# A change to a kernel

A Trainium2 kernel in raw Bass. Each change is traced through the code before it is run; then its result is given, and at the end why.

## The inputs

From the reference program:

~~~python
kernel_name = 'mk_gnn_preln_d4_gnn_r32_f04e7c'
~~~

The reference program's inputs, by name, type and shape:

~~~text
x: float32 [3125, 256]
src: int32 [50000]
dst: int32 [50000]
edge_attr_64: float32 [50000, 64]
edge_type_8: int32 [50000]
edge_weight: float32 [50000]
L0_gnn_weight: float32 [8, 256, 256]
L0_gnn_h_bias: float32 [256]
L0_gnn_loop_weight: float32 [256, 256]
L1_gnn_W1_self: float32 [256, 512]
L1_gnn_W1_neigh: float32 [256, 512]
L1_gnn_b1: float32 [512]
L1_gnn_W2_pool: float32 [512, 512]
L1_gnn_b2_pool: float32 [512]
L1_gnn_W2_self: float32 [512, 512]
L1_gnn_W2_neigh: float32 [512, 512]
L1_gnn_b2: float32 [512]
L1_gnn_W3_neigh: float32 [512, 512]
L1_gnn_b3: float32 [512]
L1_gnn_W4_self: float32 [512, 512]
L1_gnn_W4_neigh: float32 [512, 512]
L1_gnn_b4: float32 [512]
L1_gnn_W_fc: float32 [512, 256]
L1_gnn_b_fc: float32 [256]
L2_gnn_weight: float32 [256, 256]
L3_gnn_weight: float32 [320, 256]
L3_gnn_bias: float32 [256]
~~~

## The kernel

This version passes the check below. Parts that the changes do not touch are left out, as marked.

~~~python
from contextlib import ExitStack
import numpy as np
import concourse.bass as bass
from concourse import mybir
F32 = mybir.dt.float32
BF16 = mybir.dt.bfloat16
I32 = mybir.dt.int32
ALU = mybir.AluOpType
ACT = mybir.ActivationFunctionType
P = 128
UN = 5
def build_gnn(nc, x_in, src_in, dst_in, attr_in, type_in, weight_in,
              w0_in, b0_in, loop_in,
              w1s_in, w1n_in, b1_in, wp_in, bp_in, w2s_in, w2n_in, b2_in, w3_in, b3_in,
              w4s_in, w4n_in, b4_in, wfc_in, bfc_in, wl2_in, wl3_in, bl3_in, out):
    N, D = x_in.shape
    (E,) = src_in.shape
    R = w0_in.shape[0]
    HID = w1s_in.shape[1]
    DE = attr_in.shape[1]
    T = 5 * (-(-N // (P * 5)))
    NP = T * P
    TI = T // UN
    CAP = 41
    SPW = 32
    GB = 8
    ROUNDS = 2 * GB * (-(-(E // P + T) // (2 * GB)))
    RI = ROUNDS // (2 * GB)
    RC = ROUNDS + CAP
    EP = max(p for p in range(1, P + 1) if E % p == 0)
    EC = E // EP
    HC = 40
    HS = EC // HC
    assert EC % HC == 0 and HS % 2 == 0
    ZROW = NP
    REC = 3 * SPW + 3
    SPILLS = T + -(-E // SPW)
    KD, KH = D // P, HID // P
    EPS = 1e-5
    HALF = float(np.float32(0.5) ** np.float32(0.5))
    SLOTS2 = [u % 2 for u in range(UN)]
    USES = [3, 2]
    with ExitStack() as ctx:
        def sb(name, shape, dt=F32):
            return ctx.enter_context(nc.sbuf_tensor(name, shape, dt))
        def sem(name):
            return ctx.enter_context(nc.semaphore(name))
        def sems(prefix, names):
            return {n: sem(f"{prefix}_{n}") for n in names.split()}
        def dram(name, shape, dt=F32):
            return nc.dram_tensor(name, shape, dt)
# ... lines 52 to 65 left out
        acc = sb("acc", [P, T * HID])
        H = sb("H", [P, T, HID])
        G = sb("G", [P, GB, HID])
        attr_sum = sb("attr_sum", [P, T, DE])
        idx = sb("idx", [P, 2, RC], I32)
        wt = sb("wt", [P, RC])
        round_tile = sb("round_tile", [1, RC], I32)
        wreg = sb("wreg", [P, 3 * KH * HID])
        tile_in = sb("tile_in", [P, 2, HID])
        tile_T = sb("tile_T", [P, 2, HID])
        stats = sb("stats", [P, T, 6])
        mv = sb("mv", [P, T, 2])
        std = sb("std", [P, T])
        rstd = sb("rstd", [P, T])
        nmr = sb("nmr", [P, T])
        recs = sb("recs", [P, T, 3], I32)
        node_of = sb("node_of", [P, T], I32)
        degf = sb("degf", [P, T])
        startf = sb("startf", [P, T])
        outdeg = sb("outdeg", [P, T])
        win_at = sb("win_at", [P, T], I32)
        attr_at = sb("attr_at", [P, T], I32)
        attr_lo = sb("attr_lo", [P, T])
        attr_hi = sb("attr_hi", [P, T])
        attr_atf = sb("attr_atf", [P, T])
        pool_at2 = sb("pool_at2", [P, 1], I32)
        ones_row = sb("ones_row", [1, P])
        rdeg = sb("rdeg", [P, T])
        rdeg1 = sb("rdeg1", [P, T])
        norm_in = sb("norm_in", [P, T])
        norm_out = sb("norm_out", [P, T])
# ... lines 97 to 102 left out
        ident = sb("ident", [P, P])
# ... lines 104 to 122 left out
        ps_T = [ctx.enter_context(nc.psum_tensor(f"ps_T{i}", [P, HID], F32)) for i in range(2)]
        ps_o = [ctx.enter_context(nc.psum_tensor(f"ps_o{i}", [P, HID], F32)) for i in range(5)]
        ps_m = ctx.enter_context(nc.psum_tensor("ps_m", [P, HID], F32))
        acc512 = acc[:, :].rearrange("p (t f) -> p t f", t=T)
        acc256 = acc[:, 0:T * D].rearrange("p (t f) -> p t f", t=T)
        POOL_AT = [*range(3 * UN, 5 * UN), *range(2 * UN), 13, 14, 10, 11, 12]
# ... lines 129 to 135 left out
        wl2 = wreg[:, 0:KD * D].rearrange("p (k n) -> p k n", k=KD)
# ... lines 137 to 139 left out
        UPPER = T * D
# ... lines 141 to 164 left out
        def fold_buf(i):
            a = KH * D + i * KH * HID
            return Hflat[:, a:a + KH * HID].rearrange("p (k n) -> p k n", k=KH)
        f_left, f_leftT, f_F, f_M, f_S = [fold_buf(i) for i in range(5)]
        f_row = Hflat[0:1, KH * D + 5 * KH * HID:KH * D + 5 * KH * HID + 2 * HID].rearrange("p (a n) -> p a n", a=2)
        f_bias = tile_in[:, :, :].rearrange("p s f -> p (s f)").rearrange("p (a k n) -> p a k n", a=2, k=KH)
        f_bcol = stats[:, 0:4, 0:4]
        ld = sems("ld", "edges x zero_x w0 loopw zero tail rec keys nodes x2 l2 l3")
        pr = sems("pr", "const hot hist sums carry key turned pos placed nodes norm x flat out_counts out_stored out_in norm_in")
        win_in = [sem(f"win_in{i}") for i in range(TI)]
        spb = sems("spb", "run dve window stored")
        ea = sems("ea", "at in step sum dve load window")
        fo = sems("fo", "turned lhs done out left right bias bcol")
        made = "in turned lhs mm"
        L = {"t0": sems("t0", f"{made} out kept sent0 sent1"), "tm": sems("tm", "out kept"),
             "thp": sems("thp", f"{made} out kept"), "tv": sems("tv", f"{made} out"),
             "tg": sems("tg", "out"),
             "t2": sems("t2", f"{made} out"), "t3": sems("t3", "out"), "ro": sems("ro", f"{made} kept out")}
        SENDERS = "tm thp tv tg t2 t3 ro".split()
        sent = [sem(f"sent{u}") for u in range(UN)]
        gather_in = [[sem(f"gather_in{h}_{u}") for u in range(GB)] for h in range(2)]
        rows_in = [sem(f"rows_in{h}") for h in range(2)]
        acc_done = sem("acc_done")
        SPL = [sems(f"spl{n}", "dve load row") for n in range(7)]
        dve_chain = sem("dve_chain")
        act_chain = sem("act_chain")
        ln_var = sem("ln_var")
        ln_std = sem("ln_std")
        ln_ready = sem("ln_ready")
        whole = sem("whole")
        PER_PASS = GB + ROUNDS
        MARKS = 24
        mark = sb("mark", [1, MARKS])
        HOT0 = 3
        SPB_AT, SPB_PER = 2, 13
        EA_AT, EA_PER = 2, 9
        FOLD = [(w4s_in, [(f_wfc, f_F, 0, D)]),
# ... lines 202 to 207 left out
        FOLD_BIAS = {1: ((2, 3), [biasA]), 4: ((0, 1), [biasC, biasB])}
        FOLDED = sum(v.shape[0] // P * len(outs) for v, outs in FOLD) + 3
        class Chain:
            def __init__(self, eng, s):
                self.eng, self.sem, self.base, self.n = eng, s, 0, 0
            def __call__(self, ins):
                ins.then_inc(self.sem, 1)
                self.n += 1
            def sync(self):
                self.eng.wait_ge(self.sem, self.base + self.n)
            def link(self, ins):
                self(ins)
                self.sync()
        def w(eng, s, v):
            if not isinstance(v, int) or v > 0:
                eng.wait_ge(s, v)
        def apart(eng):
            eng.nop(nofuse=True)
        def loop(eng, n, body, chain=None, first=0, head=1, tail=0):
            start = chain.n if chain else 0
            for i in range(first, first + head):
                body(i)
            done = chain.n if chain else 0
            per = (done - start) // head if chain else 0
            at = first + head
            if n - tail > at:
                with eng.Fori(at, n - tail) as i:
                    if chain:
                        chain.base, chain.n = (i - at) * per + done, 0
                    body(i)
                    if chain:
                        assert chain.n == per
                if chain:
                    chain.base, chain.n = 0, done + (n - tail - at) * per
            for i in range(n - tail, n):
                body(i)
        def is_last(i, u):
            return isinstance(i, int) and i == TI - 1 and u == UN - 1
        def previous(i, u):
            return (i, u - 1) if u else (i - 1, UN - 1)
        def following(i, u):
            return (i, u + 1) if u + 1 < UN else (i + 1, 0)
        def with_next(now, ahead=None, before=None):
            def body(i):
                for u in range(UN):
                    more = not is_last(i, u)
                    j, v = following(i, u)
                    if before and more:
                        before(j, v)
                    if ahead and more and v:
                        ahead(j, v)
                    now(i, u)
                    if ahead and more and not v:
                        ahead(j, v)
            return body
        def slot_sent(eng, ph, i, u):
            if not (isinstance(i, int) and i == 0):
                eng.wait_ge(sent[u], 16 * (SENDERS.index(ph) * TI + i))
        def lag(u):
            return 1 if u == 0 else 2
        def gathered(wide, h, u):
            return G[:, u, 0:HID] if wide == HID else G[:, u, h * D:(h + 1) * D]
        def slot_uses(i, u):
            if isinstance(i, int) and i == 0:
                return u
            return (i - 1) * USES[u % 2] + u // 2 + (UN if u % 2 == 0 else 0)
        block = ctx.enter_context(nc.Block())
        @block.sync
        def _(sp):
# ... lines 277 to 280 left out
            FT = N // P
# ... lines 282 to 307 left out
            def row_numbers(n):
                kind = 1 if n == 0 else 0
                def body(i):
                    for h in range(2):
                        for u in range(GB):
                            w(sp, gather_in[h][u], (n * RI + i) * 16)
                        sp.dma_start(slot_idx[:, h, :], idx[:, kind, bass.ds(i * 2 * GB + h * GB, GB)])\
                            .then_inc(rows_in[h], 16)
                loop(sp, RI, body)
# ... lines 317 to 330 left out
        def _(po):
# ... lines 332 to 379 left out
            def scatter(ph, table, width, rows=None, **bound):
                for t in range(T):
                    po.wait_ge(L[ph]["out"], t + 1)
                    po.indirect_dma_start(out=table, out_offset=bass.IndirectOffsetOnAxis(ap=node_of[:, t:t + 1], axis=0),
                                          in_=rows(t) if rows else G[:, t % UN, 0:width], in_offset=None, **bound).then_inc(sent[t % UN], 16)
                for u in range(UN):
                    po.wait_ge(sent[u], 16 * TI * (SENDERS.index(ph) + 1))
            def gathers(n, table, width):
# ... lines 388 to 391 left out
                            po.tensor_copy(pool_at2[:, :], attr_at[:, bass.ds(i - 1, 1)]).then_inc(ea["at"], 1)
# ... lines 393 to 409 left out
                S = SPL[n]
# ... lines 411 to 421 left out
            def spill_attributes():
                with po.If(q_total):
                    with po.Fori(0, q_total) as q:
                        po.wait_ge(ea["dve"], q * EA_PER + 1)
                        po.dma_start(sp_rec[:, :], spill[bass.ds(q, 1), :, :].rearrange("q p c -> p (q c)"))\
                            .then_inc(ea["load"], 16)
                        po.wait_ge(ea["dve"], q * EA_PER + 1 + EA_AT)
                        apart(po)
                        po.indirect_dma_start(out=sp_attr, out_offset=None, in_=attr_row,
                                              in_offset=bass.IndirectOffsetOnAxis(ap=sp_at[:, :], axis=1))\
                            .then_inc(ea["window"], 16)
# ... lines 433 to 448 left out
        def _(act):
            ch = Chain(act, act_chain)
            def roots(n):
                act.wait_ge(ln_var, n + 1)
                act.activation(std[:, :], std[:, :], ACT.Sqrt).then_inc(ln_std, 1)
            def tile_turned(i, u, per=1):
                T_, s = i * UN + u, u % 2
                w(act, S["mm"], (T_ + 1 - lag(u)) * per)
                act.wait_ge(S["turned"], T_ + 1)
                act.activation(tile_T[:, s, :], ps_T[s][:, :], ACT.Copy).then_inc(S["lhs"], 1)
            def folded_in(n, tile):
                last = act.value_load(ends[0:1, bass.ds(tile, 1)], min_val=1, max_val=ROUNDS)
                act.wait_ge(acc_done, n * PER_PASS + GB + last)
                apart(act)
            def spilled(n):
                with act.If(act_q_total):
                    act.wait_ge(whole, n + 1)
            roots(0)
            S = L["t0"]
            act.wait_ge(ln_ready, 1)
            def go_in(i, u, tile=None, ago=None):
                T_ = i * UN + u if tile is None else tile
                w(act, S["turned"], T_ + 1 - (ago or lag(u)))
                apart(act)
                act.activation(tile_in[:, u % 2, 0:D], x[:, T_, :], ACT.Relu, bias=nmr[:, bass.ds(T_, 1)],
                               scale=rstd[:, bass.ds(T_, 1)]).then_inc(S["in"], 1)
            def turned0(i, u, tile=None, ago=None):
                T_ = i * UN + u if tile is None else tile
                w(act, S["mm"], (T_ + 1 - (ago or lag(u))) * 5)
                act.wait_ge(S["turned"], T_ + 1)
                act.activation(tile_T[:, u % 2, 0:D], ps_T[u % 2][:, 0:D], ACT.Copy).then_inc(S["lhs"], 1)
            def rows_out(i, u, tile=None):
                T_ = i * UN + u if tile is None else tile
# ... lines 482 to 492 left out
            def first_tiles(t):
                go_in(0, 0, t, 1)
                turned0(0, 0, t, 1)
                rows_out(0, 0, t)
# ... lines 497 to 510 left out
            for n, (v, outs) in enumerate(FOLD):
                rows = v.shape[0]
                if n:
                    act.wait_ge(fo["turned"], turned)
                act.dma_start(f_left[:, 0:rows // P, :], v.rearrange("(m p) k -> p m k", p=P)).then_inc(fo["left"], 16)
                for k in range(KH):
                    act.wait_ge(fo["turned"], turned + 1)
                    if n and k == 0:
                        act.wait_ge(fo["done"], done)
                    act.activation(f_leftT[:, k, 0:rows], ps_T[k % 2][:, 0:rows], ACT.Copy).then_inc(fo["lhs"], 1)
                    turned += 1
                for (_, dest, lo, width) in outs:
                    for m in range(rows // P):
                        done += 1
                        act.wait_ge(fo["done"], done)
                        act.activation(dest[:, m, lo:lo + width], ps_o[m][:, 0:width], ACT.Copy).then_inc(fo["out"], 1)
                if n in FOLD_BIAS:
                    pair, dests = FOLD_BIAS[n]
                    if n == 4:
                        act.wait_ge(fo["turned"], turned)
                    act.wait_ge(fo["bias"], 16 * 6)
                    for a, b in enumerate(pair):
                        for k in range(KH):
# ... lines 534 to 537 left out
                    for dest in dests:
                        done += 1
                        act.wait_ge(fo["done"], done)
                        act.activation(dest[:, :], ps_m[:, :], ACT.Copy).then_inc(fo["out"], 1)
            act_q_total = act.value_load(small_i[0:1, 3, 0:1], min_val=0, max_val=SPILLS)
            roots(1)
            S = L["tm"]
            act.wait_ge(ln_ready, 2)
            def rows_h(i):
                for u in range(UN):
                    T_ = i * UN + u
                    slot_sent(act, "tm", i, u)
                    apart(act)
                    act.activation(G[:, u, 0:D], x[:, T_, :], ACT.Relu, bias=nmr[:, bass.ds(T_, 1)],
                                   scale=rstd[:, bass.ds(T_, 1)]).then_inc(S["out"], 1)
                    act.activation(H[:, T_, 0:D], x[:, T_, :], ACT.Relu, bias=nmr[:, bass.ds(T_, 1)],
                                   scale=rstd[:, bass.ds(T_, 1)]).then_inc(S["kept"], 1)
            loop(act, TI, rows_h)
            act.wait_ge(S["kept"], T)
            S = L["thp"]
            spilled(1)
            def pool_in(i, u):
                T_, s = i * UN + u, u % 2
                folded_in(1, T_)
                w(act, S["turned"], T_ + 1 - lag(u))
                apart(act)
                act.activation(tile_in[:, s, 0:D], H[:, T_, 0:D], ACT.Copy).then_inc(S["in"], 1)
                act.activation(tile_in[:, s, D:2 * D], acc256[:, T_, :], ACT.Identity, scale=rdeg[:, bass.ds(T_, 1)])\
                    .then_inc(S["in"], 1)
            def pool_turned(i, u):
                tile_turned(i, u, 2)
            def pool_out(i, u):
                T_, bank = i * UN + u, 2 * (u % 2)
                act.wait_ge(S["mm"], 2 * T_ + 1)
                at = POOL_AT[T_] if isinstance(i, int) else T_ - 2 * UN
                apart(act)
                act.activation(acc512[:, at, :], ps_o[bank][:, :], ACT.Relu).then_inc(S["out"], 1)
                act.wait_ge(S["mm"], 2 * T_ + 2)
                apart(act)
                act.activation(H[:, T_, :], ps_o[bank + 1][:, :], ACT.Copy).then_inc(S["kept"], 1)
            pool_in(0, 0)
            pool_turned(0, 0)
            loop(act, TI, with_next(pool_out, pool_turned, pool_in), head=2, tail=1)
            act.wait_ge(S["kept"], T)
            S = L["tv"]
            spilled(2)
            def max_tile(i, u):
                T_, s = i * UN + u, u % 2
                folded_in(2, T_)
                w(act, S["turned"], T_ + 1 - lag(u))
                apart(act)
                act.activation(tile_in[:, s, :], acc512[:, T_, :], ACT.Copy).then_inc(S["in"], 1)
                tile_turned(i, u)
                act.wait_ge(S["mm"], T_ + 1)
                apart(act)
                act.activation(H[:, T_, :], ps_o[u][:, :], ACT.Copy).then_inc(S["out"], 1)
            loop(act, TI, with_next(max_tile))
            roots(2)
            S = L["t2"]
            act.wait_ge(ln_ready, 3)
            def in2(i, u):
                T_ = i * UN + u
                w(act, S["turned"], T_ + 1 - lag(u))
                apart(act)
                act.activation(tile_in[:, u % 2, 0:D], x[:, T_, :], ACT.Relu, bias=nmr[:, bass.ds(T_, 1)],
                               scale=rstd[:, bass.ds(T_, 1)]).then_inc(S["in"], 1)
            def out2(i, u):
                if isinstance(i, int) and i == 0 and u == 0:
                    return
                i, u = previous(i, u)
                slot_sent(act, "t2", i, u)
                act.wait_ge(S["mm"], i * UN + u + 1)
                act.activation(G[:, u, 0:D], ps_o[u][:, 0:D], ACT.Copy).then_inc(S["out"], 1)
            in2(0, 0)
            loop(act, TI, with_next(out2, before=in2), tail=1)
            out2(TI, 0)
            act.wait_ge(pr["norm"], 1)
            act.activation(normtmp[:, :, :], normtmp[:, :, :], ACT.Sqrt).then_inc(pr["norm"], 1)
            roots(3)
            S = L["t3"]
            act.wait_ge(ln_ready, 4)
            def rows3(i):
                for u in range(UN):
                    T_ = i * UN + u
                    slot_sent(act, "t3", i, u)
                    apart(act)
                    act.activation(G[:, u, 0:D], x[:, T_, :], ACT.Relu, bias=nmr[:, bass.ds(T_, 1)],
                                   scale=rstd[:, bass.ds(T_, 1)]).then_inc(S["out"], 1)
            loop(act, TI, rows3)
            S = L["ro"]
            act.wait_ge(pr["norm_in"], 1)
            spilled(6)
            def last_tile(i, u):
                T_, s = i * UN + u, u % 2
                folded_in(6, T_)
                w(act, S["turned"], T_ + 1 - lag(u))
                apart(act)
                act.activation(tile_in[:, s, 0:D], acc256[:, T_, :], ACT.Identity, scale=norm_in[:, bass.ds(T_, 1)])\
                    .then_inc(S["in"], 1)
                act.activation(tile_in[:, s, D:D + DE], attr_sum[:, T_, :], ACT.Identity, scale=norm_in[:, bass.ds(T_, 1)])\
                    .then_inc(S["in"], 1)
                w(act, S["mm"], T_ + 1 - lag(u))
                act.wait_ge(S["turned"], T_ + 1)
                act.activation(tile_T[:, s, 0:D], ps_T[s][:, 0:D], ACT.Copy).then_inc(S["lhs"], 1)
                act.activation(tile_T[0:DE, s, D:D + P], ps_T[s][0:DE, D:D + P], ACT.Copy).then_inc(S["lhs"], 1)
                act.wait_ge(S["mm"], T_ + 1)
                apart(act)
                act.activation(acc256[:, T_, :], ps_o[u][:, 0:D], ACT.Relu).then_inc(S["kept"], 1)
            loop(act, TI, with_next(last_tile))
        @block.tensor
        def _(pe):
            pe.wait_ge(pr["const"], 8)
            def turn(S, T_, s, widths, n_in=1):
                pe.wait_ge(S["in"], (T_ + 1) * n_in)
                for k, width in enumerate(widths):
                    mm = pe.transpose(ps_T[s][0:width, k * P:(k + 1) * P], tile_in[:, s, k * P:k * P + width], ident[:, :])
                mm.then_inc(S["turned"], 1)
            def count(step, s, first):
                pe.wait_ge(pr["hot"], HOT0 + step * 2 + 2)
                for c in range(HC):
                    mm = pe.matmul(ps_m[0:T, 0:P], hi_hot[:, s, c, :], lo_hot[:, s, c, :],
                                   start=first and c == 0, stop=c == HC - 1, skip_group_check=True)
                mm.then_inc(pr["hist"], 1)
            S = L["t0"]
            def turn0(i, u, tile=None, ago=None):
                T_ = i * UN + u if tile is None else tile
                w(pe, S["lhs"], T_ + 1 - (ago or lag(u)))
                turn(S, T_, u % 2, [P] * KD)
            def multiply0(i, u, tile=None):
                T_ = i * UN + u if tile is None else tile
                s = u % 2
                pe.wait_ge(S["lhs"], T_ + 1)
                for c in range(4):
                    w(pe, S["out"], (T_ - 1) * 4 + c + 1)
# ... lines 672 to 676 left out
                for k in range(KD):
                    pe.matmul(ps_o[4][:, 0:D], tile_T[:, s, k * P:(k + 1) * P], loopw[:, k, :], start=k == 0, stop=False)
                pe.matmul(ps_o[4][:, 0:D], ident[:, :], x[:, T_, :], start=False, stop=True).then_inc(S["mm"], 1)
            def first_tiles(t):
                turn0(0, 0, t, 1)
                for s in range(2):
                    count(t * 2 + s, s, isinstance(t, int) and s == 0)
                if isinstance(t, int):
                    pe.wait_ge(ld["loopw"], 1)
                multiply0(0, 0, t)
            loop(pe, UN, first_tiles)
            pe.wait_ge(pr["sums"], 1)
            pe.matmul(ps_m[0:T, 0:2], upper, tot, start=True, stop=True).then_inc(pr["carry"], 1)
            pe.wait_ge(pr["key"], 1)
            for a, row in enumerate((0, 3, 4)):
                mm = pe.transpose(ps_m[:, P + a * 32:P + a * 32 + T], hist[:, row, :], ident[0:T, 0:T])
            mm.then_inc(pr["turned"], 1)
            turn0(1, 0)
            loop(pe, TI, with_next(multiply0, before=turn0), first=1, tail=1)
            pe.wait_ge(S["out"], 4 * T)
            pe.wait_ge(S["kept"], T)
            def count_src(i):
                count(HS + i, 0, isinstance(i, int))
# ... lines 700 to 703 left out
            for n, (v, outs) in enumerate(FOLD):
                rows = v.shape[0]
                pe.wait_ge(fo["left"], 16 * (n + 1))
                for k in range(KH):
                    if turned >= 2:
                        pe.wait_ge(fo["lhs"], turned - 1)
                    for m in range(rows // P):
                        mm = pe.transpose(ps_T[k % 2][:, m * P:(m + 1) * P], f_left[:, m, k * P:(k + 1) * P], ident[:, :])
# ... lines 712 to 725 left out
                if n in FOLD_BIAS:
                    bcol += 2 * KH
                    pe.wait_ge(fo["bcol"], bcol)
                    pe.wait_ge(fo["out"], out_n)
                    def add(a, right, width, first, last=False):
                        for k in range(KH):
                            mm = pe.matmul(ps_m[:, 0:width], f_bias[:, a, k, :], right[:, k, 0:width],
                                           start=first and k == 0, stop=last and k == KH - 1, skip_group_check=True)
                        return mm
                    def add_row(r, width):
                        return pe.matmul(ps_m[:, 0:width], ones_row[:, :], f_row[0:1, r, 0:width],
                                         start=False, stop=True, skip_group_check=True)
# ... lines 738 to 742 left out
                    else:
                        add(0, f_S, HID, True)
                        add(1, f_M, HID, False, True).then_inc(fo["done"], 1)
                        out_n += 1
                        pe.wait_ge(fo["out"], out_n)
# ... lines 748 to 751 left out
            def pool_and_y():
                S = L["thp"]
                def turn_next(i, u):
                    w(pe, S["lhs"], i * UN + u + 1 - lag(u))
                    turn(S, i * UN + u, u % 2, [P] * KH, 2)
                def multiply(i, u):
                    T_, s = i * UN + u, u % 2
                    pe.wait_ge(S["lhs"], T_ + 1)
                    for bank, weights, row, free in ((2 * s, w_hp, biasB, "out"), (2 * s + 1, w_y, biasC, "kept")):
                        w(pe, S[free], T_ + 1 - lag(u))
                        for k in range(KH):
                            pe.matmul(ps_o[bank][:, :], tile_T[:, s, k * P:(k + 1) * P], weights[:, k, :],
                                      start=k == 0, stop=False)
                        pe.matmul(ps_o[bank][:, :], ones_row[:, :], row[0:1, :], start=False, stop=True).then_inc(S["mm"], 1)
                turn_next(0, 0)
                loop(pe, TI, with_next(multiply, before=turn_next), tail=1)
                pe.wait_ge(S["out"], T)
                pe.wait_ge(S["kept"], T)
            def product(ph, widths, weights, wide, lhs_per=1, n_in=1, row=None, add=None, free="out", ahead=True):
                S = L[ph]
                def turn_next(i, u):
                    w(pe, S["lhs"], (i * UN + u + 1 - lag(u)) * lhs_per)
                    turn(S, i * UN + u, u % 2, widths, n_in)
                def multiply(i, u):
                    T_, s = i * UN + u, u % 2
                    pe.wait_ge(S["lhs"], (T_ + 1) * lhs_per)
                    w(pe, S[free], T_ + 1 - UN)
                    for k, width in enumerate(widths):
                        mm = pe.matmul(ps_o[u][:, 0:wide], tile_T[0:width, s, k * P:(k + 1) * P], weights[0:width, k, :],
                                       start=k == 0, stop=row is None and add is None and k == len(widths) - 1)
                    if row is not None:
                        mm = pe.matmul(ps_o[u][:, 0:wide], ones_row[:, :], row, start=False, stop=True)
                    if add is not None:
                        mm = pe.matmul(ps_o[u][:, 0:wide], ident[:, :], add[:, T_, :], start=False, stop=True)
                    mm.then_inc(S["mm"], 1)
                def own(i, u):
                    turn_next(i, u)
                    multiply(i, u)
                if ahead:
                    turn_next(0, 0)
                    loop(pe, TI, with_next(multiply, before=turn_next), tail=1)
                else:
                    loop(pe, TI, with_next(own))
                pe.wait_ge(S[free], T)
            pe.wait_ge(fo["out"], out_n)
            pool_and_y()
            product("tv", [P] * KH, w_v, HID, add=H, ahead=False)
            pe.wait_ge(ld["l2"], 16)
            product("t2", [P] * KD, wl2, D)
            pe.wait_ge(ld["l3"], 48)
            product("ro", [P] * KD + [DE], wl3, D, lhs_per=2, n_in=2, row=biasC[0:1, 0:D], free="kept", ahead=False)
        @block.vector
        def _(ve):
            ch = Chain(ve, dve_chain)
            marks = (mark[:, k:k + 1] for k in range(MARKS))
            bc = lambda a, n: a.unsqueeze(2).to_broadcast([a.shape[0], a.shape[1], n])
            ve.wait_ge(pr["const"], 8)
            ch(ve.tensor_copy(iota_f[:, :], iota_i[:, :]))
            ch(ve.tensor_copy(part_f[:, :], part_i[:, :]))
            ch(ve.tensor_copy(iota_b, iota_i[:, :]))
            ch(ve.memset(idx[:, 0, :], ZROW))
# ... lines 813 to 825 left out
            ve.scalar_tensor_tensor(out=e3i[:, :, 1], in0=edge_i[:, 1, :], scalar=float(R), in1=edge_i[:, 2, :],
                                    op0=ALU.mult, op1=ALU.add).then_inc(pr["hot"], 1)
            ve.tensor_copy(e3[:, :, 2], edge_i[:, 3, :].bitcast(F32)).then_inc(pr["hot"], 1)
            def layer_norm(n):
                def sums(i):
                    for u in range(UN):
                        ch(ve.bn_stats(stats[:, i * UN + u, :], x[:, i * UN + u, :]))
                loop(ve, TI, sums, ch)
                ch.sync()
                for t in range(T):
                    ch(ve.bn_aggr(mv[:, t, :], stats[:, t, :]))
                ch.sync()
                ve.tensor_scalar(std[:, :], mv[:, :, 1], EPS, None, ALU.add).then_inc(ln_var, 1)
                ve.wait_ge(ln_std, n + 1)
                ch.link(ve.reciprocal(rstd[:, :], std[:, :]))
                if n == 3:
                    ch.link(ve.tensor_tensor(rstd[:, :], rstd[:, :], norm_out[:, :], ALU.mult))
                ve.scalar_tensor_tensor(out=nmr[:, :], in0=mv[:, :, 0], scalar=-1.0, in1=rstd[:, :],
                                        op0=ALU.mult, op1=ALU.mult).then_inc(ln_ready, 1)
            ve.wait_ge(ld["x"], 32)
            layer_norm(0)
            ve.wait_ge(ld["w0"], 16 * (R + 2))
            ve.tensor_scalar(loopw, loopw, HALF, None, ALU.mult).then_inc(ld["loopw"], 1)
            def hot(a, step, s):
                at = bass.ds(step * HC, HC)
                ve.tensor_tensor(lo_hot[:, s, :, :], bc(edge_b[:, 2 * a, at], P),
                                 iota_b[0:EP, :].unsqueeze(1).to_broadcast([EP, HC, P]), ALU.is_equal)\
                    .then_inc(pr["hot"], 1)
                ve.tensor_tensor(hi_hot[:, s, :, :], bc(edge_b[:, 2 * a + 1, at], T),
                                 iota_b[0:EP, 0:T].unsqueeze(1).to_broadcast([EP, HC, T]), ALU.is_equal)\
                    .then_inc(pr["hot"], 1)
            def hot_dst(i):
                for s in range(2):
                    w(ve, pr["hist"], i * 2 + s - 1)
                    hot(0, i * 2 + s, s)
# ... lines 861 to 874 left out
            ve.tensor_copy(hist[:, 4, :], hist[:, 7, :]).then_inc(pr["key"], 1)
            ve.wait_ge(pr["turned"], 1)
            for a in range(3):
                ch(ve.tensor_copy(cols[:, a, :], ps_m[:, P + a * 32:P + a * 32 + T]))
# ... lines 879 to 982 left out
            def tile_turned(S, wide, last=None):
                def step(i, u):
                    T_, s = i * UN + u, u % 2
                    w(ve, S["mm"], T_ + 1 - lag(u))
                    ve.wait_ge(S["turned"], T_ + 1)
                    ve.tensor_copy(tile_T[:, s, 0:wide], ps_T[s][:, 0:wide]).then_inc(S["lhs"], 1)
                    if last:
                        ve.tensor_copy(tile_T[0:last, s, wide:wide + P], ps_T[s][0:last, wide:wide + P]).then_inc(S["lhs"], 1)
                return step
            def rounds(n, wide, kind, beside=None, head=1, turns=RI, between=None):
                view = acc256 if wide == D else acc512
                piece = T * wide // GB
                for k in range(GB):
                    ve.memset(acc[:, k * piece:(k + 1) * piece], 0.0).then_inc(acc_done, 1)
                def fold_in(t, row, weight):
                    if kind == "weighted":
                        return ve.scalar_tensor_tensor(out=view[:, t, :], in0=row, scalar=weight, in1=view[:, t, :],
                                                       op0=ALU.mult, op1=ALU.add)
                    return ve.tensor_tensor(view[:, t, :], view[:, t, :], row, ALU.max if kind == "max" else ALU.add)
                def body(i):
                    for h in range(2):
                        first = i * 2 * GB + h * GB
                        _, tiles = nc.values_load_multi_w_load_instructions(
                            round_tile[0:1, bass.ds(first, GB)], engines=[ve.engine], min_val=0, max_val=T - 1,
                            skip_runtime_bounds_check_because="the numbers of tiles, written by this program")
                        for u in range(GB):
                            ve.wait_ge(gather_in[h][u], (n * RI + i + 1) * 16)
                            ve.wait_ge(acc_done, n * PER_PASS + GB + first + u)
                            fold_in(tiles[u], gathered(wide, h, u), wt[:, bass.ds(first + u, 1)]).then_inc(acc_done, 1)
                def body_beside(i):
                    if beside:
                        beside(i)
                    body(i)
                loop(ve, turns, body_beside, head=head)
                if between:
                    between()
                    loop(ve, RI, body, first=turns, head=0)
                ve.wait_ge(acc_done, (n + 1) * PER_PASS)
                S = SPL[n]
                ve.memset(next(marks), 0.0).then_inc(S["dve"], 1)
                with ve.If(q_total):
                    with ve.Fori(0, q_total) as q:
                        ve.wait_ge(S["load"], q * 16 + 16)
                        apart(ve)
                        t = ve.value_load(sp_rec[0:1, 3 * SPW:3 * SPW + 1], min_val=0, max_val=T - 1)
                        at = SPW if n == 0 else 0
                        with ve.Fori(0, SPW) as j:
                            m = q * SPW + j
                            ve.wait_ge(S["dve"], m * 2 + 1)
                            ve.tensor_copy(sp_idx[:, :], sp_rec[:, bass.ds(j + at, 1)]).then_inc(S["dve"], 1)
                            ve.wait_ge(S["row"], m * 16 + 16)
                            fold_in(t, G[:, 0, 0:wide], sp_rec[:, bass.ds(j + 2 * SPW, 1)].bitcast(F32))\
                                .then_inc(S["dve"], 1)
                            ve.wait_ge(S["dve"], m * 2 + 3)
                ve.memset(next(marks), 0.0).then_inc(whole, 1)
            def hot_src(i):
                ve.wait_ge(pr["hist"], HS + i)
                hot(1, i, 0)
            def bias_and_counts():
                ve.wait_ge(ld["x2"], 16)
                ch.link(ve.tensor_tensor(x[:, :, :], x[:, :, :], biasA[:, 0:D].unsqueeze(1).to_broadcast([P, T, D]), ALU.add))
                ve.wait_ge(pr["hist"], 2 * HS)
                ve.tensor_copy(src_counts, ps_m[0:T, 0:P]).then_inc(pr["out_counts"], 1)
            rounds(0, D, "sum", hot_src, turns=HS, between=bias_and_counts)
            x2 = x[:, :, :].rearrange("p t f -> p (t f)")
# ... lines 1048 to 1050 left out
            def attributes(i):
                if isinstance(i, int) and i < 2:
                    return
                st = Chain(ve, ea["step"])
                st.base = (i - 2) * 3
                at = bass.ds(i - 2, 1)
                st.link(ve.tensor_scalar(mask[:, 0, :], iota_f[:, 0:CAP], attr_lo[:, at], None, ALU.is_ge))
                st.link(ve.scalar_tensor_tensor(out=mask[:, 1, :], in0=iota_f[:, 0:CAP], scalar=attr_hi[:, at],
                                                in1=mask[:, 0, :], op0=ALU.is_lt, op1=ALU.mult))
                ve.wait_ge(ea["in"], (i - 1) * 16)
                av = attr_win.rearrange("p (j f) -> p j f", f=DE)
                st.link(ve.tensor_tensor(av, av, bc(mask[:, 1:2, :].rearrange("p a j -> p (a j)"), DE), ALU.mult))
                ve.tensor_reduce(attr_sum[:, i - 2, :], attr_win.rearrange("p (j f) -> p f j", f=DE),
                                 mybir.AxisListType.X, ALU.add).then_inc(ea["sum"], 1)
            def spill_attributes():
                ve.wait_ge(ea["sum"], T)
                ve.memset(next(marks), 0.0).then_inc(ea["dve"], 1)
                with ve.If(q_total):
                    with ve.Fori(0, q_total) as q:
                        sc = Chain(ve, ea["dve"])
                        sc.base = q * EA_PER + 1
                        ve.wait_ge(ea["load"], q * 16 + 16)
                        apart(ve)
                        t = ve.value_load(sp_rec[0:1, 3 * SPW:3 * SPW + 1], min_val=0, max_val=T - 1)
                        sc.link(ve.tensor_scalar(sp_f[:, 2:3], sp_rec[:, 3 * SPW + 1:3 * SPW + 2], float(E - SPW), None, ALU.min))
                        sc(ve.tensor_scalar(sp_at[:, :], sp_f[:, 2:3], float(DE), None, ALU.mult))
                        assert sc.n == EA_AT
                        sc.link(ve.tensor_tensor(sp_f[:, 3:4], sp_rec[:, 3 * SPW + 1:3 * SPW + 2], sp_f[:, 2:3], ALU.subtract))
                        sc(ve.tensor_tensor(sp_f[:, 0:1], sp_f[:, 3:4], sp_rec[:, 3 * SPW + 2:3 * SPW + 3], ALU.add))
                        sc.link(ve.tensor_scalar(sp_m[:, 0, :], iota_f[:, 0:SPW], sp_f[:, 3:4], None, ALU.is_ge))
                        sc.link(ve.scalar_tensor_tensor(out=sp_m[:, 1, :], in0=iota_f[:, 0:SPW], scalar=sp_f[:, 0:1],
                                                        in1=sp_m[:, 0, :], op0=ALU.is_lt, op1=ALU.mult))
                        ve.wait_ge(ea["window"], q * 16 + 16)
                        av = sp_attr.rearrange("p (j f) -> p j f", f=DE)
                        sc.link(ve.tensor_tensor(av, av, bc(sp_m[:, 1:2, :].rearrange("p a j -> p (a j)"), DE), ALU.mult))
                        sc.link(ve.tensor_reduce(sp_sum[:, :], sp_attr.rearrange("p (j f) -> p f j", f=DE),
                                                 mybir.AxisListType.X, ALU.add))
                        sc.link(ve.tensor_tensor(attr_sum[:, t, :], attr_sum[:, t, :], sp_sum[:, :], ALU.add))
                        assert sc.n == EA_PER
# ... lines 1090 to 1092 left out
            for u in range(UN):
                ve.wait_ge(sent[u], 16 * TI * (SENDERS.index("thp") + 1))
            rounds(2, HID, "max")
            ve.wait_ge(L["tv"]["in"], T)
# ... lines 1097 to 1099 left out
            def g_rows(i):
                for u in range(UN):
                    T_ = i * UN + u
                    ch.link(ve.tensor_tensor(H[:, T_, D:2 * D], H[:, T_, D:2 * D], acc512[:, T_, D:2 * D], ALU.add))
                    slot_sent(ve, "tg", i, u)
                    ve.scalar_tensor_tensor(out=G[:, u, 0:D], in0=H[:, T_, D:2 * D], scalar=rdeg1[:, bass.ds(T_, 1)],
                                            in1=biasA[:, D:2 * D], op0=ALU.mult, op1=ALU.add).then_inc(L["tg"]["out"], 1)
            loop(ve, TI, g_rows, ch)
            ch.link(ve.tensor_tensor(H[:, :, 0:D], H[:, :, 0:D], acc512[:, :, 0:D], ALU.add))
            ch.link(ve.tensor_tensor(H[:, :, 0:D], H[:, :, 0:D], bc(rdeg1[:, :], D), ALU.mult))
            ch.link(ve.tensor_tensor(x[:, :, :], x[:, :, :], H[:, :, 0:D], ALU.add))
            rounds(4, D, "sum", attributes, head=2)
            for i in range(RI, T + 2):
                attributes(i)
            spill_attributes()
            ch.link(ve.tensor_tensor(acc256, acc256, bc(rdeg[:, :], D), ALU.mult))
            ch.link(ve.tensor_tensor(x2, x2, acc2, ALU.add))
            layer_norm(2)
            S = L["t2"]
            loop(ve, TI, with_next(tile_turned(S, D)))
            ve.wait_ge(pr["out_in"], 16 * T)
            ve.tensor_scalar(normtmp[:, 1, :], outdeg[:, :], 1.0, None, ALU.max).then_inc(pr["norm"], 1)
            rounds(5, D, "weighted")
            ve.wait_ge(pr["norm"], 2)
            ve.reciprocal(norm_in[:, :], normtmp[:, 0, :]).then_inc(pr["norm_in"], 1)
            ch(ve.reciprocal(norm_out[:, :], normtmp[:, 1, :]))
            ch.link(ve.scalar_tensor_tensor(out=x2, in0=acc2, scalar=0.0, in1=x2, op0=ALU.max, op1=ALU.add))
            layer_norm(3)
            rounds(6, D, "sum")
            for t in range(T):
                ve.wait_ge(L["ro"]["kept"], t + 1)
                ve.tensor_tensor(acc256[:, t, :], acc256[:, t, :], x[:, t, :], ALU.add).then_inc(L["ro"]["out"], 1)
_INS = ['x', 'src', 'dst', 'edge_attr_64', 'edge_type_8', 'edge_weight',
        'L0_gnn_weight', 'L0_gnn_h_bias', 'L0_gnn_loop_weight',
        'L1_gnn_W1_self', 'L1_gnn_W1_neigh', 'L1_gnn_b1', 'L1_gnn_W2_pool', 'L1_gnn_b2_pool',
        'L1_gnn_W2_self', 'L1_gnn_W2_neigh', 'L1_gnn_b2', 'L1_gnn_W3_neigh', 'L1_gnn_b3',
        'L1_gnn_W4_self', 'L1_gnn_W4_neigh', 'L1_gnn_b4', 'L1_gnn_W_fc', 'L1_gnn_b_fc',
        'L2_gnn_weight', 'L3_gnn_weight', 'L3_gnn_bias']
def kernel(**inputs):
    import concourse.bacc as _bacc
# ... lines 1140 to 1143 left out
    for name in _INS:
        a = np.ascontiguousarray(inputs[name])
        arrays[f"in_{name}_dram"] = a
        args.append(nc.dram_tensor(f"in_{name}_dram", a.shape, _mybir.dt.from_np(a.dtype), kind="ExternalInput").ap())
    args.append(nc.dram_tensor("out_0_dram", arrays["in_x_dram"].shape, F32, kind="ExternalOutput").ap())
# ... lines 1149 to 1152 left out
~~~

## The check

Each version is built for the chip and then run in the instruction-level simulator with its race detector on. The run must end, and the outputs must be finite and agree with the reference within bounds. A version can fail by a data race, a semaphore race, a deadlock, NaN or inf, wrong values, a read of memory that it has not written, or a refusal by the build. The simulator fills memory that was never written with NaN and refuses most reads of bytes that still belong to an earlier tile. The race detector takes semaphore waits and drains, with what follows from them, as order. Queue order serves between TensorE's matmuls and transposes, except in the row-tile case below; on another engine it does not order a compute instruction's write after an earlier compute instruction's read, whatever the distance. It also counts as data races, when nothing orders them, two engines on one PSUM bank and 32-partition quadrant, reads included; two matmuls from different row tiles of one tiling mode into one bank and quadrant; and two Pool instructions in which different Q7 cores both read or both write the same 16 partitions, the cores being counted from each operand's start partition. A wait on an engine's compute instruction covers its earlier compute instructions. Most reads of SBUF or PSUM bytes last written under another tensor's name are refused, padding included.

## Change 1, to the kernel above

~~~diff
--- before.py
+++ after.py
@@ -78,6 +78,9 @@
         std = sb("std", [P, T])
         rstd = sb("rstd", [P, T])
         nmr = sb("nmr", [P, T])
+        row_sum = sb("row_sum", [P, T])
+        neg_mean = sb("neg_mean", [P, T])
+        squares = sb("squares", [P, T])
         recs = sb("recs", [P, T, 3], I32)
         node_of = sb("node_of", [P, T], I32)
         degf = sb("degf", [P, T])
@@ -179,7 +182,8 @@
         L = {"t0": sems("t0", f"{made} out kept sent0 sent1"), "tm": sems("tm", "out kept"),
              "thp": sems("thp", f"{made} out kept"), "tv": sems("tv", f"{made} out"),
              "tg": sems("tg", "out"),
-             "t2": sems("t2", f"{made} out"), "t3": sems("t3", "out"), "ro": sems("ro", f"{made} kept out")}
+             "t2": sems("t2", f"in added moments centred turned lhs mm kept out"),
+             "t3": sems("t3", "in added moments kept out"), "ro": sems("ro", f"{made} kept out")}
         SENDERS = "tm thp tv tg t2 t3 ro".split()
         sent = [sem(f"sent{u}") for u in range(UN)]
         gather_in = [[sem(f"gather_in{h}_{u}") for u in range(GB)] for h in range(2)]
@@ -592,38 +596,44 @@
                 apart(act)
                 act.activation(H[:, T_, :], ps_o[u][:, :], ACT.Copy).then_inc(S["out"], 1)
             loop(act, TI, with_next(max_tile))
+            def moments(S, n, i, u, **scaled):
+                T_, s = i * UN + u, u % 2
+                at = bass.ds(T_, 1)
+                folded_in(n, T_)
+                act.activation(tile_in[:, s, 0:D], acc256[:, T_, :], **scaled).then_inc(S["in"], 1)
+                act.wait_ge(S["added"], T_ + 1)
+                apart(act)
+                act.activation(x[:, T_, :], ps_o[u][:, 0:D], ACT.Copy, accum_out=row_sum[:, at]).then_inc(S["moments"], 1)
+                act.wait_ge(S["moments"], T_ * 3 + 1)
+                apart(act)
+                act.activation(neg_mean[:, at], row_sum[:, at], ACT.Identity, scale=-1.0 / D).then_inc(S["moments"], 1)
+                act.wait_ge(S["moments"], T_ * 3 + 2)
+                apart(act)
+                act.activation(tile_in[:, s, D:2 * D], x[:, T_, :], ACT.Square, bias=neg_mean[:, at],
+                               accum_out=squares[:, at]).then_inc(S["moments"], 1)
+            spilled(4)
+            def tile2(i, u):
+                S = L["t2"]
+                T_, s = i * UN + u, u % 2
+                moments(S, 4, i, u, func=ACT.Identity, scale=rdeg[:, bass.ds(T_, 1)])
+                act.activation(tile_in[:, s, 0:D], x[:, T_, :], ACT.Relu, bias=neg_mean[:, bass.ds(T_, 1)]).then_inc(S["centred"], 1)
+                act.wait_ge(S["turned"], T_ + 1)
+                act.activation(tile_T[:, s, 0:D], ps_T[s][:, 0:D], ACT.Copy).then_inc(S["lhs"], 1)
+                act.wait_ge(S["mm"], T_ + 1)
+                apart(act)
+                act.activation(acc256[:, T_, :], ps_m[:, 0:D], ACT.Copy).then_inc(S["kept"], 1)
+            loop(act, TI, with_next(tile2))
             roots(2)
-            S = L["t2"]
-            act.wait_ge(ln_ready, 3)
-            def in2(i, u):
-                T_ = i * UN + u
-                w(act, S["turned"], T_ + 1 - lag(u))
-                apart(act)
-                act.activation(tile_in[:, u % 2, 0:D], x[:, T_, :], ACT.Relu, bias=nmr[:, bass.ds(T_, 1)],
-                               scale=rstd[:, bass.ds(T_, 1)]).then_inc(S["in"], 1)
-            def out2(i, u):
-                if isinstance(i, int) and i == 0 and u == 0:
-                    return
-                i, u = previous(i, u)
-                slot_sent(act, "t2", i, u)
-                act.wait_ge(S["mm"], i * UN + u + 1)
-                act.activation(G[:, u, 0:D], ps_o[u][:, 0:D], ACT.Copy).then_inc(S["out"], 1)
-            in2(0, 0)
-            loop(act, TI, with_next(out2, before=in2), tail=1)
-            out2(TI, 0)
             act.wait_ge(pr["norm"], 1)
             act.activation(normtmp[:, :, :], normtmp[:, :, :], ACT.Sqrt).then_inc(pr["norm"], 1)
+            spilled(5)
+            def tile3(i, u):
+                S = L["t3"]
+                T_ = i * UN + u
+                moments(S, 5, i, u, func=ACT.Relu)
+                act.activation(acc256[:, T_, :], x[:, T_, :], ACT.Relu, bias=neg_mean[:, bass.ds(T_, 1)]).then_inc(S["kept"], 1)
+            loop(act, TI, with_next(tile3))
             roots(3)
-            S = L["t3"]
-            act.wait_ge(ln_ready, 4)
-            def rows3(i):
-                for u in range(UN):
-                    T_ = i * UN + u
-                    slot_sent(act, "t3", i, u)
-                    apart(act)
-                    act.activation(G[:, u, 0:D], x[:, T_, :], ACT.Relu, bias=nmr[:, bass.ds(T_, 1)],
-                                   scale=rstd[:, bass.ds(T_, 1)]).then_inc(S["out"], 1)
-            loop(act, TI, rows3)
             S = L["ro"]
             act.wait_ge(pr["norm_in"], 1)
             spilled(6)
@@ -797,7 +807,25 @@
             pool_and_y()
             product("tv", [P] * KH, w_v, HID, add=H, ahead=False)
             pe.wait_ge(ld["l2"], 16)
-            product("t2", [P] * KD, wl2, D)
+            def add_to_x(S, i, u):
+                T_, s = i * UN + u, u % 2
+                pe.wait_ge(S["in"], T_ + 1)
+                pe.matmul(ps_o[u][:, 0:D], ident[:, :], tile_in[:, s, 0:D], start=True, stop=False)
+                pe.matmul(ps_o[u][:, 0:D], ident[:, :], x[:, T_, :], start=False, stop=True).then_inc(S["added"], 1)
+            def tile2(i, u):
+                S = L["t2"]
+                T_, s = i * UN + u, u % 2
+                add_to_x(S, i, u)
+                pe.wait_ge(S["centred"], T_ + 1)
+                for k in range(KD):
+                    mm = pe.transpose(ps_T[s][:, k * P:(k + 1) * P], tile_in[:, s, k * P:(k + 1) * P], ident[:, :])
+                mm.then_inc(S["turned"], 1)
+                pe.wait_ge(S["lhs"], T_ + 1)
+                for k in range(KD):
+                    mm = pe.matmul(ps_m[:, 0:D], tile_T[:, s, k * P:(k + 1) * P], wl2[:, k, :], start=k == 0, stop=k == KD - 1)
+                mm.then_inc(S["mm"], 1)
+            loop(pe, TI, with_next(tile2))
+            loop(pe, TI, with_next(lambda i, u: add_to_x(L["t3"], i, u)))
             pe.wait_ge(ld["l3"], 48)
             product("ro", [P] * KD + [DE], wl3, D, lhs_per=2, n_in=2, row=biasC[0:1, 0:D], free="kept", ahead=False)
         @block.vector
@@ -838,8 +866,6 @@
                 ve.tensor_scalar(std[:, :], mv[:, :, 1], EPS, None, ALU.add).then_inc(ln_var, 1)
                 ve.wait_ge(ln_std, n + 1)
                 ch.link(ve.reciprocal(rstd[:, :], std[:, :]))
-                if n == 3:
-                    ch.link(ve.tensor_tensor(rstd[:, :], rstd[:, :], norm_out[:, :], ALU.mult))
                 ve.scalar_tensor_tensor(out=nmr[:, :], in0=mv[:, :, 0], scalar=-1.0, in1=rstd[:, :],
                                         op0=ALU.mult, op1=ALU.mult).then_inc(ln_ready, 1)
             ve.wait_ge(ld["x"], 32)
@@ -1112,19 +1138,28 @@
             for i in range(RI, T + 2):
                 attributes(i)
             spill_attributes()
-            ch.link(ve.tensor_tensor(acc256, acc256, bc(rdeg[:, :], D), ALU.mult))
-            ch.link(ve.tensor_tensor(x2, x2, acc2, ALU.add))
-            layer_norm(2)
-            S = L["t2"]
-            loop(ve, TI, with_next(tile_turned(S, D)))
+            def centred_rows(ph, n):
+                S = L[ph]
+                ve.wait_ge(S["kept"], T)
+                ve.tensor_scalar(std[:, :], squares[:, :], 1.0 / D, EPS, ALU.mult, ALU.add).then_inc(ln_var, 1)
+                ve.wait_ge(ln_std, n + 1)
+                ch.link(ve.reciprocal(rstd[:, :], std[:, :]))
+                if n == 3:
+                    ch.link(ve.tensor_tensor(rstd[:, :], rstd[:, :], norm_out[:, :], ALU.mult))
+                def rows(i):
+                    for u in range(UN):
+                        T_ = i * UN + u
+                        slot_sent(ve, ph, i, u)
+                        ve.tensor_scalar(G[:, u, 0:D], acc256[:, T_, :], rstd[:, bass.ds(T_, 1)], None, ALU.mult).then_inc(S["out"], 1)
+                loop(ve, TI, rows)
+            centred_rows("t2", 2)
             ve.wait_ge(pr["out_in"], 16 * T)
             ve.tensor_scalar(normtmp[:, 1, :], outdeg[:, :], 1.0, None, ALU.max).then_inc(pr["norm"], 1)
             rounds(5, D, "weighted")
             ve.wait_ge(pr["norm"], 2)
             ve.reciprocal(norm_in[:, :], normtmp[:, 0, :]).then_inc(pr["norm_in"], 1)
             ch(ve.reciprocal(norm_out[:, :], normtmp[:, 1, :]))
-            ch.link(ve.scalar_tensor_tensor(out=x2, in0=acc2, scalar=0.0, in1=x2, op0=ALU.max, op1=ALU.add))
-            layer_norm(3)
+            centred_rows("t3", 3)
             rounds(6, D, "sum")
             for t in range(T):
                 ve.wait_ge(L["ro"]["kept"], t + 1)
~~~

### Trace

1. The diff, hunk by hunk.
   - Hunk 1 adds SBUF `row_sum`, `neg_mean` and `squares`, each `[P, T]`.
   - Hunk 2 gives `L["t2"]` the semaphores `added moments centred kept` and gives `L["t3"]` `in added moments kept out`.
   - Hunk 3 (ACT) replaces `in2`, `out2` and `rows3` by `moments`, `tile2` and `tile3`. It touches `tile_in`, `tile_T`, `x`, `acc256`, `ps_o[u]`, `ps_T[s]`, `ps_m`, and moves `roots(2)` and `roots(3)`.
   - Hunk 4 (PE) replaces `product("t2", ...)` by `add_to_x` and `tile2`, and adds a t3 loop.
   - Hunk 5 drops the `n == 3` branch from `layer_norm`.
   - Hunk 6 (DVE) removes the x updates, `layer_norm(2)`, `layer_norm(3)` and the t2 `tile_turned` loop. It adds `centred_rows`, called before `rounds(5, ...)` and before `rounds(6, ...)`.

2. Sizes. `POOL_AT` has 10 + 10 + 5 = 25 entries, so T = 25, UN = 5 and TI = 5. The printed use of `tile_in[:, s, D:2 * D]` fits HID = 2·D. The three new tensors add 300 bytes per partition, so growth is small.

3. New names, first reads.
   - `row_sum[:, at]` is written by `accum_out` of the Copy, which increments `moments`. The read of it follows `act.wait_ge(S["moments"], T_ * 3 + 1)`.
   - `neg_mean` is read after `T_ * 3 + 2`. Each tile makes three increments: tile 0 ends at 3, tile 12 at 39 and tile 24 at 75, so the thresholds agree.
   - `squares` is read by DVE after `kept` reaches T. The `kept` increment is on an ACT instruction later than the Square, and a wait on an instruction covers the earlier ones. All three have a writer before the first read.

4. Can ACT overwrite `tile_in[:, s, 0:D]` while PE still reads it? Since s = u % 2, u = 4 and the next u = 0 share slot 0.
   - In t2, ACT leaves a tile only after `act.wait_ge(S["mm"], T_ + 1)`, and PE issues that product after its transposes.
   - The later Relu into the same slot follows `act.wait_ge(S["added"], T_ + 1)`, which covers PE's read of the first contents.
   - In t3, `added` at T_+1 covers the only PE read. Before t2, `max_tile` waited on `mm` for its last tile. This slot is safe.

5. The Square writes `tile_in[:, s, D:2 * D]` on every tile, possibly twice running in slot 0. Between two such writes in t2 stands `centred`, then PE's `turned`, then ACT's wait. In t3 the next tile's `in` is waited on by PE, and ACT waits on `added`. Both chains cover the earlier Square.

6. PSUM. `ps_o[u]` is written by PE, then read by ACT after `added`; PE's next write to that bank comes a whole trip later, behind a later `in`. For `ps_m`, PE writes after `lhs` T_+1, which ACT posts after its previous `kept` read. `ps_T[s]` is written after `centred` T_+1, which is posted after the earlier ACT copy. The pair of matmuls into `ps_o[u]` starts with `start=True`; the Trainium skill's PSUM page says the first matmul of a group must clear the bits. No two engines meet in a bank here.

7. Does any wait lack its increment? DVE waits for `kept` ≥ 25 and then posts `ln_var`. ACT reaches `roots(2)` after its 25 tiles and waits for `ln_var` ≥ 3: layers 0 and 1 gave 2, so t2 gives 3 and t3 gives 4. `ln_ready` 3 and 4 lost both their posts and their waits. `tile2` needs `acc_done` up to the tile's last round in pass 4, which DVE posts without needing ACT. For t3, `pr["norm"]` is posted by DVE before `rounds(5)`, and ACT answers it before `tile3`. No cycle appears.

8. Values. `x` becomes acc·rdeg + x in t2 and relu(acc) + x in t3, matching the removed DVE lines. Variance is the sum of squares over D, plus EPS. The factor `rstd` is applied after the Relu, and in t2 after the linear product; it is positive, so it commutes. `norm_out` moved into `centred_rows` for n == 3, and `ch.link` there also covers its unlinked reciprocal.

9. G slots. At i = 0 `slot_sent` does not wait, and DVE writes `G[:, u, 0:D]` after having read gathered rows from G. `ve.wait_ge(acc_done, (n + 1) * PER_PASS)` covers those folds, and spill folds are covered by `m * 2 + 3`. This write is ordered.

10. What separates `centred_rows` from the memsets of the next `rounds`? The reader is `ve.tensor_scalar(G[:, u, 0:D], acc256[:, T_, :], ...).then_inc(S["out"], 1)`. For t3 the next DVE lines are `rounds(6, D, "sum")`, which opens with `ve.memset(acc[:, k * piece:(k + 1) * piece], 0.0)`. There is no wait between the two. The removed code had `ch.link(...)` after its last read of `acc2`, and the waits inside `layer_norm(3)`.

11. Which reads are covered by hand? `slot_sent` at trip i waits for `sent[u]` at 16·(idx·5 + i), which is Pool's scatter of the row made at trip i − 1.
    - First trip, i = 0: no wait, tiles 0–4 read.
    - Middle trip, i = 2, u = 1: covers tile 6 and everything DVE did before it.
    - Last trip, i = 4, u = 4: covers reads through tile 19. The reads of tiles 20–24 are never waited on.

12. Which bytes do the memsets hit? With T·D/8 = 25·D/8, a piece is 3.125 tiles. Pieces 0–5 reach tile 18.75. Piece 6 covers tiles 18.75–21.875, and piece 7 covers 21.875–25. Pieces 6 and 7 therefore write the bytes of tiles 20–24 that DVE's last five instructions read. DVE's wait on `gather_in` comes only in `body`, after all the memsets.

13. Does DVE's own order save it? The check says queue order on an engine other than TensorE does not order a write after an earlier read, whatever the distance. Only a wait would, and none is printed between them for t3. After t2 there is `ve.wait_ge(pr["out_in"], 16 * T)` before `rounds(5)`. Its poster is in left-out Pool or sync lines, so that place stays undecided; the t3 place does not depend on it.

14. Remaining doubt: `attr_win` and `sp_attr` are defined in lines left out, so their overlap with anything ACT now writes during pass 4 cannot be judged. That is not needed for the finding.

15. Weighing. Semaphore counts, values, PSUM use and first reads hold. The write-after-read on `acc256` tiles 20–24 between `centred_rows("t3", 3)` and the memsets of `rounds(6)` is unordered on every schedule. The forecast is that the race detector will report a data race on `acc`, at `rounds(6)` or already at `rounds(5)`.

Verdict before the run: it fails with a data race (chance of passing: 6 in 100).

### Result

The version failed with a data race.

~~~text
RaceCondition: Single-core race (core 0)
WRITE(acc) without proper synchronization with prior op READ(acc) which is DVE instruction #2669, but this WRITE is only synchronized with DVE instructions through #2668.
Prior Instruction I-13620 : DVE TensorScalarPtr out=[dt.float32@G_set:[[4096, 128], [1, 256]]] in=[dt.float32@acc_set:R[DVE_tmp_13627][[12800, 128], [1, 256]], dt.float32@rstd_set:R[DVE_tmp_13631][[25, 128], [1, 1]]] op0=AluOpType.mult reverse0=False op1=AluOpType.bypass reverse1=False apply_transpose=False is_tensor_scalar_addr=False is_scalar_tensor_tensor=False is_tensor_tensor_scan=False negate_second_output=False  update:S[t2_out]++1
Current Instruction I-13699 : DVE Memset out=[dt.float32@acc_set+4800:[[12800, 128], [1, 800]]] mode=Const constant=0  update:S[acc_done]++1
~~~

## Trying a fix

Steps 10 to 13 hold the cause; the run met it at `rounds(5)`: the read updates `t2_out`, and `acc_set+4800` with 800 columns is memset piece 6. One wait on `S["out"]` for T, ending `centred_rows`, must cover every row read and serves t2 and t3.

~~~diff
--- before.py
+++ after.py
@@ -1153,4 +1153,5 @@
                         ve.tensor_scalar(G[:, u, 0:D], acc256[:, T_, :], rstd[:, bass.ds(T_, 1)], None, ALU.mult).then_inc(S["out"], 1)
                 loop(ve, TI, rows)
+                ve.wait_ge(S["out"], T)
             centred_rows("t2", 2)
             ve.wait_ge(pr["out_in"], 16 * T)
~~~

Each of the 25 row instructions increments `S["out"]` once, so the wait ends after DVE's own last row and needs nothing from another engine; all reads of `acc256` and `rstd` then precede the memsets. It brings no deadlock and no space. The remaining risk is a fault hidden in pass 5 or 6, where `tile3` and the left-out loads had not been fully run; the printed waits there appear complete. Chance of passing: 86 in 100.

The patched version passed the check.

The run confirms that one wait closes the reported race, and that no further fault stops the version in the simulator; it was not run on a chip. The patch cures the fault for the check with a real order. It gives up nothing of the change. The same line serves t3, whose race no run showed alone.

## Why change 1 failed

The deciding rule comes from the check: on DVE, queue order does not order a write after an earlier read. The message applies it.

In the passing kernel `ch.link(ve.tensor_tensor(x2, x2, acc2, ALU.add))` and, for t3, the linked `scalar_tensor_tensor` waited on the last `acc2` read.

Eleven DVE instructions lie between this pair, the Trainium skill calls the VectorE queue strict FIFO, and its measured hazard is read-after-write, gone after one intervening op.

On a chip. Only the checker objects to this; by the code and the pages no harm to the result on a chip follows (not run).

The trace in hindsight. Steps 10 to 13 decided it, with the right cause.

Step 11 is false in "never waited on": `body` later waits on `acc_done`, after the memsets, which covers those reads. What holds is that no wait that covers them comes before the memsets.

Step 13 is false in "Only a wait would": the check also takes drains as order.

Step 13 left the t2 place open because the poster of `pr["out_in"]` is left out. The result settles it: that wait does not cover the read in the message, and the first race is at `rounds(5)`. The t3 place that the trace relied on was not reached; its race is not run, and the patched version has the wait there too.

Step 14 rested on left-out lines; the patched version passed with the same buffers.

To carry over. When a linked whole-tensor DVE operation is replaced by a per-tile loop, check which wait or drain covers the last trip's reads before a later write of the same buffer; a slot wait that lags one trip leaves the last UN tiles uncovered.
